# A change to a kernel

A Trainium2 kernel in raw Bass. Each change is traced through the code before it is run; then its result is given, and at the end why.

## The inputs

From the reference program:

~~~python
kernel_name = 'mk_conv_preact_d4_conv_nchw64_r2_b1ac08'
~~~

The reference program's inputs, by name, type and shape:

~~~text
x: float32 [32, 32, 56, 56]
L0_conv_W: float32 [56, 56]
L1_conv_spatial_weight: float32 [25]
L2_conv_w: float32 [1, 1, 3]
L3_conv_temperature: float32 [4, 1, 1]
L3_conv_w_qkv: float32 [160, 32]
L3_conv_w_dw3: float32 [160, 1, 3, 3]
L3_conv_w_dw5: float32 [160, 1, 5, 5]
L3_conv_w_dw7: float32 [160, 1, 7, 7]
L3_conv_w_fuse: float32 [160, 480]
L3_conv_b_fuse: float32 [160]
L3_conv_w_proj: float32 [32, 32]
~~~

## The kernel

This version passes the check below. Parts that the changes do not touch are left out, as marked.

~~~python
from contextlib import ExitStack
from itertools import chain
import numpy as np
import concourse.bass as bass
from concourse import mybir
B, C, H, W = 32, 32, 56, 56
N = H * W
P = 128
TB = P // C
T = B // TB
CS = C // 2
UB = P // CS
U = B // UB
# ... lines 14 to 17 left out
XPN = WP * WP + 4
# ... lines 19 to 26 left out
NP = 4
# ... lines 28 to 56 left out
def pair_views(buf, piece, unit):
    base, nb, sb, j0, ng, sg, w, d = piece
    u = unit
    if sg == 0:
        if sb == 0:
            lo = (base + j0) * u
            return buf[:, lo:lo + w * u], buf[:, lo + d * u:lo + (d + w) * u]
        r = buf[:, base * u:(base + nb * sb) * u].rearrange("p (b r) -> p b r", r=sb * u)
        return r[:, :, j0 * u:(j0 + w) * u], r[:, :, (j0 + d) * u:(j0 + d + w) * u]
    if sb == 0:
        r = buf[:, (base + j0) * u:(base + j0 + ng * sg) * u].rearrange(
            "p (g two k) -> p g two k", two=2, k=w * u)
        return r[:, :, 0, :], r[:, :, 1, :]
    r = buf[:, base * u:(base + nb * sb) * u].rearrange("p (b r) -> p b r", r=sb * u)
    r = r[:, :, j0 * u:(j0 + ng * sg) * u].rearrange("p b (g two k) -> p b g two k", two=2, k=w * u)
    return r[:, :, :, 0, :], r[:, :, :, 1, :]
def packed_view(buf, at, piece, unit):
    _, nb, sb, _, ng, sg, w, _ = piece
    r = buf[:, at * unit:(at + size(piece)) * unit]
    if sg == 0:
        return r if sb == 0 else r.rearrange("p (b k) -> p b k", b=nb)
    if sb == 0:
        return r.rearrange("p (g k) -> p g k", g=ng)
    return r.rearrange("p (b g k) -> p b g k", b=nb, g=ng)
def placed(stages):
    out, at = [], 0
    for pieces in stages:
        rows, here = [], 0
        for piece in pieces:
# ... lines 86 to 92 left out
    for rows in stages:
        first, second = [], []
        for piece, at in rows:
# ... lines 96 to 117 left out
def touched(lot):
    base = set()
    for (at, nb, sb, j0, ng, sg, w, d), _ in lot:
# ... lines 121 to 127 left out
ROW_NET, ROW_PAIRS = placed(network(N))
# ... lines 129 to 132 left out
LOT_TMP = max(at + max(sum(size(x) for x, _ in second) for _, second in part)
              for (_, at), part in zip(LOT_AT, (ROW_LOTS[:LAST_LEVEL], ROW_LOTS[LAST_LEVEL:])))
for q, (first, second) in enumerate(ROW_LOTS):
    assert sum(size(x) for x, _ in first + second) == ROW_NET[q][2]
# ... lines 137 to 139 left out
IMG_NET, IMG_PAIRS = placed(network(H))
TMP = max(max(n for _, _, n in ROW_NET), W * max(n for _, _, n in IMG_NET))
# ... lines 142 to 144 left out
def program(nc, x, wdct_t, keep, ident_in, same_batch, same_head, shifts, sw, gate_w, temp,
# ... lines 146 to 148 left out
    ctx = ExitStack()
    with ctx:
        img = nc.dram_tensor("img", (2, B, N), f32).ap()
        ydct = nc.dram_tensor("ydct", (B, 2, N), f32).ap()
        x3d = nc.dram_tensor("x3d", (B * C, N), f32).ap()
# ... lines 154 to 159 stand in the diff
        x3_t = x3d.rearrange("(t p) n -> t p n", p=P)
        xpad_t = xpad.rearrange("(t p) n -> t p n", p=P)
        prod_t = prodd.rearrange("(t p) n -> t p n", p=P)
        ydct_t = ydct.rearrange("(t b) c n -> t b c n", b=TB)
        xpad_u = xpad.rearrange("(u b c) n -> u b c n", b=UB, c=C)
        def sb(name, shape, dt=f32):
            return ctx.enter_context(nc.sbuf_tensor(name, shape, dt))
        arena = sb("arena", [P, ARENA])
        masks = sb("masks", [P, 4, TMP], u8)
# ... lines 169 to 177 left out
        psum = ctx.enter_context(nc.psum_tensor("psum", [P, 8, 512], f32))
        def take(state, cols):
            at = state[0]
            state[0] += cols
# ... lines 182 to 190 stand in the diff
        def end_round(eng, name):
# ... lines 192 to 203 stand in the diff
            link(nc.vector.scalar_tensor_tensor(out=spare, in0=spare, scalar=-0.5, in1=square,
# ... lines 205 to 216 stand in the diff
        diag = take(st, 25 * P).rearrange("p (k m) -> p k m", k=25)
        ones4 = take(st, P)
# ... lines 219 to 237 left out
        def setup_sync(sp):
            for dst, src in ((ident[:, :], ident_in), (ones4, same_batch), (head1[:, :], same_head), (wdct[0:H, :], wdct_t),
                             (swc, sw), (gwc, gate_w), (shf, shifts.rearrange("j p m -> p j m")),
                             (tempc[:, :], temp), (keep_f[0:H].rearrange("p (c i j) -> p c i j", c=2, i=8), keep)):
                sp.dma_start(dst, src).then_inc(s_const, 16)
            for g, (c0, cn) in enumerate(parts):
                for j in range(3):
                    sp.dma_start(fz[g][0:cn, j, :], fuse_t[j * O + c0:j * O + c0 + cn, :]).then_inc(s_const, 16)
# ... lines 246 to 332 left out
        def setup_tensor(pe):
            pe.wait_ge(s_const, 16 * CONSTS)
            pe.wait_ge(s_img, 32)
            for i in range(8):
                if i >= 4:
                    pe.wait_ge(s_dct1c, i - 3)
# ... lines 339 to 341 left out
                last.then_inc(s_dct1, 1)
            for i in range(8):
                pe.wait_ge(s_dct1c, i + 1)
                if i >= 4:
                    pe.wait_ge(s_dct2c, i - 3)
# ... lines 347 to 349 left out
                last.then_inc(s_dct2, 1)
            pe.wait_ge(s_taps, 1)
            for g in range(NG):
                if g >= 4:
                    pe.wait_ge(s_wcp, g - 3)
                mm = []
                for j in range(4):
                    dx = 4 * (g % 2) + j
                    if dx < 7:
                        for q, (_, cn) in enumerate(parts):
                            mm.append((wqz[q][0:cn, j, :], fs[q][0:cn, (g // 2) * 7 + dx, :]))
                for n, (a, b) in enumerate(mm):
# ... lines 362 to 374 stand in the diff
        xt = [take(st, N) for _ in range(2)]
        yt = take(st, N)
        xn = [take(st, HP * HP).rearrange("p (h w) -> p h w", w=HP) for _ in range(2)]
        rn = take(st, HP * HP).rearrange("p (h w) -> p h w", w=HP)
        EH = H // 2 + R1
# ... lines 380 to 398 left out
        a_init_done = sem("a_init")
# ... lines 400 to 642 left out
        def a_round_vector(dve, k, ends, starts):
            steps = Chain(dve)
            def beside():
# ... lines 646 to 650 left out
                if starts:
                    yield from a_start_vector(steps, 1 - k)
            a_vector(steps, k, beside())
            end_round(dve, "dve")
        def a_round_tensor(pe, ends, starts):
            a_tensor(pe, ends, starts)
# ... lines 657 to 662 stand in the diff
        st = [0]
        bin_ = take(st, XPN)
        bx = take(st, XPN)
        bini, bxi = (v[:, 0:WP * WP].rearrange("p (h w) -> p h w", w=WP)[:, R3:R3 + H, R3:R3 + W] for v in (bin_, bx))
        bk = [take(st, N), take(st, N)]
        SI = len(IMG_NET)
        def turned(v):
            return v.rearrange("p (h w) -> p w h", w=W)
        def b_load(sp, u, dst, loaded):
            for b in range(UB):
                sp.dma_start(dst[CS * b:CS * b + CS, :], xpad_u[u, b, 0:CS]).then_inc(loaded, 16)
        def b_begin(sp):
            b_load(sp, 0, bin_, b_in)
            b_load(sp, 0, bx, b_out)
        def b_sync(sp, u, beside, more=True):
            count = [0] * 4
            for d in range(2):
                for s, (at, _, n) in enumerate(IMG_NET):
                    q = d * SI + s
                    sp.wait_ge(b_mk, q + 1)
                    sp.dma_start(img_masks[2 * u + d, :, at * W:(at + n) * W], masks[:, q % 4, 0:n * W]).then_inc(b_mst[q % 4], 16)
                    count[q % 4] += 1
                    if q == 2:
                        sp.wait_ge(b_out, 16 * UB)
                    if q % 3 == 2:
                        next(beside, None)
                    if q == 5 and more:
                        sp.wait_ge(b_cp, 1)
                        sp.sem_clear(b_in)
                        b_load(sp, u + 1, bin_, b_in)
            sp.wait_ge(b_xp, 1)
            sp.sem_clear(b_out)
            for b in range(UB):
                sp.dma_start(xpad_u[u, b, 0:CS], bx[CS * b:CS * b + CS, :]).then_inc(b_out, 16)
            for _ in beside:
                pass
            for i in range(4):
                sp.wait_ge(b_mst[i], 16 * count[i])
            if not more:
                sp.wait_ge(b_out, 16 * UB)
        def unpaired(rows, n):
            free = set(range(n))
            for (base, nb, sb_, j0, ng, sg, w, d), _ in rows:
                for b in range(nb):
                    for g in range(ng):
                        for i in range(w):
                            low = base + b * sb_ + j0 + g * sg + i
                            free -= {low, low + d}
# ... lines 711 to 717 left out
        def b_scalar(act, beside):
            act.wait_ge(b_in, 16 * UB)
            nc.scalar.activation(img3(bk[0]), bini, ACT.Copy).then_inc(b_cp, 1)
            for d in range(2):
                if d == 1:
                    act.wait_ge(b_hi, SI)
                    act.wait_ge(b_cp, SI + 1)
                    nc.scalar.activation(img3(bk[0]), turned(bk[SI % 2]), ACT.Copy).then_inc(b_cp, 1)
                for s, (_, rows, _) in enumerate(IMG_NET):
                    q = d * SI + s
                    act.wait_ge(b_cp, q + 1 + d)
                    if s:
                        act.wait_ge(b_hi, q)
                    src, dst = bk[s % 2], bk[1 - s % 2]
                    runs = unpaired(rows, H)
                    for i, (lo, hi) in enumerate(runs):
                        ins = nc.scalar.activation(dst[:, W * lo:W * hi], src[:, W * lo:W * hi], ACT.Copy)
                    if runs:
                        ins.then_inc(b_cp, 1)
                    else:
                        act.sem_inc(b_cp, 1)
                    if q % 3 == 2:
                        next(beside, None)
            act.wait_ge(b_hi, 2 * SI)
            act.wait_ge(b_cp, 2 * SI + 2)
            act.wait_ge(b_out, 16 * UB)
            nc.scalar.activation(bxi, turned(bk[SI % 2]), ACT.Copy).then_inc(b_xp, 1)
            for _ in beside:
                pass
        def b_vector(dve):
            for d in range(2):
                for s, (_, rows, _) in enumerate(IMG_NET):
# ... lines 750 to 756 left out
                    for piece, at in rows:
                        lo, hi = pair_views(src, piece, W)
                        last = nc.vector.tensor_tensor(packed_view(masks[:, q % 4, :], at, piece, W), lo, hi, ALU.is_gt)
                    last.then_inc(b_mk, 1)
                    for op, side in ((ALU.min, 0), (ALU.max, 1)):
                        for piece, at in rows:
                            lo, hi = pair_views(src, piece, W)
                            last = nc.vector.tensor_tensor(pair_views(dst, piece, W)[side], lo, hi, op)
                    last.then_inc(b_hi, 1)
        st = [0]
        pay, vrow = [None, None], [None, None]
# ... lines 768 to 770 left out
        ptmp = take(st, NP * LOT_TMP)
        vtmp = take(st, TMP)
        WS_AT = st[0]
        SLOTS = 4
        SR = len(ROW_NET)
# ... lines 776 to 778 left out
        c_sems = [*c_in, c_mm, c_ev]
# ... lines 780 to 783 left out
        st = [WS_AT]
        cx = [[take(st, CSPAN).rearrange("p (h w) -> p h w", w=WP) for _ in range(TB)] for _ in range(2)]
        xpad_tb = xpad.rearrange("(t b c) n -> t b c n", b=TB, c=C)
        def c_sync(sp, t, chunks, pace):
            def load(i):
                at = CROWS * WP * chunks[i]
                for b in range(TB):
                    for j in range(4):
                        sp.dma_start(cx[i % 2][b][C * j:C * j + C].rearrange("p h w -> p (h w)"),
                                     xpad_tb[t, b, :, at + j:at + j + CSPAN]).then_inc(c_in[i % 2], 16)
            for i in range(2):
                load(i)
            for i in range(2, len(chunks)):
                for _ in range(NWD * pace):
                    yield
                sp.wait_ge(c_mm, NWD * (i - 1))
                load(i)
        def c_tensor(pe, chunks):
            n = 0
            for i in range(len(chunks)):
                pe.wait_ge(c_in[i % 2], 16 * 4 * TB * (i // 2 + 1))
                for w in range(NWD):
                    if n >= C_BANKS:
                        pe.wait_ge(c_ev, n + 1 - C_BANKS)
                    for g in range(NG):
                        y0, x0 = g // 2, 4 * (g % 2)
                        for b in range(TB):
                            last = nc.tensor.matmul(psum[C * b:C * b + C, n % C_BANKS, 0:CROWS * W],
                                                    wt[:, g, C * w:C * w + C],
                                                    cx[i % 2][b][:, y0:y0 + CROWS, x0:x0 + W], start=(g == 0),
# ... lines 814 to 823 stand in the diff
                    act.wait_ge(c_mm, n + 1)
                    nc.scalar.activation(dst[:, 448 * r:448 * r + 448], psum[:, n % C_BANKS, 0:448],
                                         ACT.Identity, bias=bias[:, w:w + 1]).then_inc(c_ev, 1)
                    n += 1
                    for _ in range(pace):
                        yield
        d_vcp, d_vlo, d_vhi, d_mk = sem("d_vcp"), sem("d_vlo"), sem("d_vhi"), sem("d_mk")
        d_cp, d_lo, d_hi = ([sem(f"d_{n}{k}") for k in range(2)] for n in ("cp", "lo", "hi"))
        d_mst = [sem(f"d_mst{i}") for i in range(4)]
        d_sems = [d_vcp, d_vlo, d_vhi, d_mk, *d_cp, *d_lo, *d_hi, *d_mst]
# ... lines 834 to 841 left out
        def d_sync(sp, t, beside):
            count = [0] * 4
            for q, (at, _, n) in enumerate(ROW_NET):
                sp.wait_ge(d_mk, q + 1)
                sp.dma_start(row_masks[t, :, at:at + n], masks[:, q % 4, 0:n]).then_inc(d_mst[q % 4], 16)
                count[q % 4] += 1
                if q:
                    for _ in range(SLOTS):
                        next(beside, None)
            for _ in beside:
                pass
            for i in range(4):
                sp.wait_ge(d_mst[i], 16 * count[i])
        def d_scalar(act, b, beside):
# ... lines 856 to 885 left out
        def d_vector(dve, b, beside):
# ... lines 887 to 895 left out
            def lower_v(q):
                for piece, at in ROW_NET[q][1]:
                    lo, hi = pair_views(vrow[b], piece, 1)
                    last = nc.vector.tensor_tensor(lo, packed_view(vtmp, at, piece, 1), hi, ALU.min)
                last.then_inc(d_vlo, 1)
            def upper_v(q):
                dve.wait_ge(d_vlo, q + 1)
                for piece, at in ROW_NET[q][1]:
                    hi = pair_views(vrow[b], piece, 1)[1]
                    last = nc.vector.tensor_tensor(hi, packed_view(vtmp, at, piece, 1), hi, ALU.max)
                last.then_inc(d_vhi, 1)
            def lower(q, k):
# ... lines 908 to 910 left out
                for piece, at, _ in lot_rows(q, k):
                    lo, hi = pair_views(pay[b], piece, NP)
                    last = nc.vector.copy_predicated(lo, wide_mask(q, piece, at), hi)
                last.then_inc(d_lo[k], 1)
            def upper(q, k):
                dve.wait_ge(d_lo[k], q + 1)
                for piece, at, here in lot_rows(q, k):
                    hi = pair_views(pay[b], piece, NP)[1]
                    last = nc.vector.copy_predicated(hi, wide_mask(q, piece, at), packed_view(ptmp, here, piece, NP))
                last.then_inc(d_hi[k], 1)
# ... lines 921 to 923 left out
            for s in range(SR):
# ... lines 925 to 932 left out
                next(beside, None)
# ... lines 934 to 937 left out
                    upper_v(s + 1)
# ... lines 939 to 949 stand in the diff
        eqt = [take(st, NM * P).rearrange("p (k m) -> p k m", m=P) for _ in range(2)]
# ... lines 951 to 963 left out
        def out1_segment(b, boxed, f):
            if boxed:
                return pay[b].rearrange("p (f n w) -> p f n w", f=NF, w=NP)[:, f, :, 0]
            return pay[b].rearrange("p (n f w) -> p f n w", f=NF, w=NP)[:, f, :, 0]
        class Pace:
            def __init__(self):
                self.at = 0
            def to(self, slot):
# ... lines 972 to 985 stand in the diff
                nc.scalar.activation(ekt[0:TC, 4 * g:4 * g + 4, :],
                                     psum[0:TC, n % 2, 0:512].rearrange("p (a m) -> p a m", m=P),
                                     ACT.Copy).then_inc(e["trc"], 1)
            def queries(a, f, g):
# ... lines 990 to 994 left out
                nc.scalar.activation(eqt[f % 2][0:TC, m[0]:m[-1] + 1, :],
                                     psum[0:TC, n % 2, 0:P * len(m)].rearrange("p (a m) -> p a m", m=P),
                                     ACT.Copy).then_inc(e["trc"], 1)
            def weights(a, f):
# ... lines 999 to 1002 left out
                nc.scalar.activation(ept[:, 4 * f:4 * f + 4, :],
                                     psum[:, 4 + n % 2, :].rearrange("p (a m) -> p a m", m=P),
                                     ACT.Copy).then_inc(e["ptc"], 1)
            for a in range(2):
                base = E_NEXT * a
# ... lines 1008 to 1019 left out
                if a:
                    for n in range(8):
                        yield from pace.to(base + E_ROOT + n)
                        act.wait_ge(e["o"], n + 1)
                        nc.scalar.activation(out1_segment(b, True, n // 2)[:, 392 * (n % 2):392 * (n % 2) + 392],
                                             psum[:, 6 + n % 2, 0:392], ACT.Copy).then_inc(e["oc"], 1)
# ... lines 1026 to 1041 left out
                for f in range(NF):
# ... lines 1043 to 1048 left out
                    if f + 2 < NF:
                        for g in range(2):
                            yield from pace.to(base + E_SEGS + E_SEG * f + 1 + g)
                            queries(a, f + 2, g)
# ... lines 1053 to 1060 stand in the diff
                ins.then_inc(e["ch"], 1)
                dve.wait_ge(e["ch"], done[0])
            for a in range(2):
                base = E_NEXT * a
                yield from pace.to(base + E_RECIP)
# ... lines 1066 to 1087 left out
            dve.wait_ge(e["oc"], 8)
            for n in range(8):
                yield from pace.to(E_NEXT + E_OUT + n)
                dve.wait_ge(e["o"], 9 + n)
                f, h = n // 2, n % 2
# ... lines 1093 to 1100 stand in the diff
                def turn(i, blocks):
                    n = count[0]
                    if n >= 2:
                        pe.wait_ge(e["trc"], n - 1)
                    for j, (f, m) in enumerate(blocks):
# ... lines 1106 to 1159 left out
        st = [NWD * N + NP * (N + LOT_TMP)]
# ... lines 1161 to 1194 left out
        def back_vector(dve, net, unit, bufs, tmps, q0=0):
            for i, (_, rows, _) in enumerate(reversed(net)):
                q = q0 + i
                for w in range(2):
                    dve.wait_ge(f_cp[w], q + 1)
                    dve.wait_ge(f_mld[w][q % 4], 16 * (q // 4 + 1))
                    for piece, at in rows:
                        lo, hi = pair_views(bufs[w], piece, unit)
                        last = nc.vector.copy_predicated(lo, packed_view(fm[w][q % 4], at, piece, unit), hi)
                    last.then_inc(f_lo[w], 1)
                for w in range(2):
                    dve.wait_ge(f_lo[w], q + 1)
                    for piece, at in rows:
                        lo, hi = pair_views(bufs[w], piece, unit)
# ... lines 1209 to 1211 left out
        st = [NWD * N]
# ... lines 1213 to 1216 left out
        uws = [arena[:, WS_AT + N * i:WS_AT + N * (i + 1)] for i in range(2)]
        u_late = [pay[1][:, N * w:N * (w + 1)] for w in range(NP)]
        u_x3 = [*uws, vrow[1]]
        u_pr = [utmp[:, 0:N], utmp[:, N:2 * N]]
        u_ld, u_in = [sem(f"u_ld{w}") for w in range(NP)], sem("u_in")
        u_first_sems = [*u_ld, u_in]
        u_raw, u_mk = sem("u_raw"), sem("u_mk")
        u_cp, u_lo, u_hi = ([sem(f"u_{n}{k}") for k in range(2)] for n in ("cp", "lo", "hi"))
# ... lines 1225 to 1235 stand in the diff
            pace = Pace()
            for w in range(NP):
# ... lines 1238 to 1244 stand in the diff
                yield from pace.to(12 + 12 * w)
                act.wait_ge(u_ld[w], 16)
                nc.scalar.activation(tile_of(w), uws[w % 2], ACT.Copy).then_inc(u_in, 1)
        def u_sync(sp, r, beside):
            for i in range(SR):
                at, _, n = ROW_NET[SR - 1 - i]
# ... lines 1251 to 1279 stand in the diff
            if r == 0:
                for w in range(NP):
                    sp.wait_ge(u_ld[w], 16)
        def u_scalar(act, r, beside):
            def braid(i):
                act.wait_ge(u_raw, 16 * NP * (i + 1))
# ... lines 1286 to 1288 left out
                nc.scalar.activation(um[i % 3][:, 0:NP * n].rearrange("p (n w) -> p w n", w=NP), masks[:, :, 0:n],
                                     ACT.Copy).then_inc(u_mk, 1)
            def keep(i, k):
                q = SR - 1 - i
                if i:
                    act.wait_ge(u_hi[k], i)
                    if q == LAST_LEVEL - 1 or k == 0:
                        act.wait_ge(u_hi[1 - k], i)
                for piece, _, here in lot_rows(q, k):
                    last = nc.scalar.activation(packed_view(utmp, here, piece, NP), pair_views(uw, piece, NP)[0],
                                                ACT.Copy)
                last.then_inc(u_cp[k], 1)
# ... lines 1301 to 1328 left out
        def u_vector(dve, beside):
            def move(i, k, side):
                q = SR - 1 - i
                for piece, at, here in lot_rows(q, k):
                    lo, hi = pair_views(uw, piece, NP)
# ... lines 1334 to 1368 left out
        st = [0]
        gin = [take(st, N) for _ in range(2)]
        gx = [take(st, N) for _ in range(2)]
        st = [NWD * N]
# ... lines 1373 to 1388 left out
        def g_sync(sp, r, more):
            for q, _ in enumerate(back_masks(sp, g_order(r))):
# ... lines 1391 to 1394 left out
                if q == 8 and more:
                    for w in range(2):
                        sp.wait_ge(f_turn, w + 1)
                        sp.sem_clear(g_ld[w])
# ... lines 1399 to 1401 left out
            for w in range(2):
                sp.wait_ge(f_add, w + 1)
                for b in range(UB):
                    sp.dma_start(out_r[r, w, b, 0:CS], gx[w][CS * b:CS * b + CS, :]).then_inc(f_st[w], 16)
            for w in range(2):
                sp.wait_ge(f_st[w], 16 * UB)
                sp.sem_clear(f_st[w])
        def g_scalar(act):
            for w in range(2):
                act.wait_ge(g_ld[w], 16 * UB)
                nc.scalar.activation(img3(gw[0][w]), turned(gin[w]), ACT.Copy).then_inc(f_turn, 1)
            back_scalar(act, IMG_NET, W, gw[0], gtmp, lambda a, w: a.wait_ge(f_turn, w + 1))
            for w in range(2):
                act.wait_ge(f_hi[w], SI)
                nc.scalar.activation(img3(gw[1][w]), turned(gw[0][w]), ACT.Copy).then_inc(f_turn, 1)
# ... lines 1417 to 1423 left out
                nc.vector.tensor_tensor(gx[w], gx[w], gw[1][w], ALU.add).then_inc(f_add, 1)
        block = ctx.enter_context(nc.Block())
# ... lines 1426 to 1431 stand in the diff
            close_round(sp, setup_sems)
            close_round(sp, [a_init_done])
            a_sync(sp, None, 0, 0)
            close_round(sp, a_sems)
            a_sync(sp, None, 1, 1)
            close_round(sp, a_sems)
            with sp.Fori(0, (T - 2) // 2) as i:
                for k in range(2):
                    a_sync(sp, i * 2 + k, i * 2 + k + 2, k)
                    close_round(sp, a_sems)
            for t in (T - 2, T - 1):
                a_sync(sp, t, None, t % 2)
                close_round(sp, a_sems)
            b_begin(sp)
            b_sync(sp, 0, iter(()))
            close_round(sp, b_sems)
# ... lines 1448 to 1461 stand in the diff
            close_round(sp, u_sems)
            g_begin(sp)
            with sp.Fori(0, GR - 1) as r:
                g_sync(sp, r, True)
                close_round(sp, f_sems)
            g_sync(sp, GR - 1, False)
            close_round(sp, f_sems + g_ld)
        @block.gpsimd
        def _(pool):
# ... lines 1471 to 1474 left out
            with pool.Fori(0, (T - 2) // 2):
                for k in range(2):
# ... lines 1477 to 1484 stand in the diff
                end_round(pool, "pool")
        @block.scalar
        def _(act):
# ... lines 1488 to 1496 left out
            a_round_scalar(act, (T - 1) % 2, True, False)
            a_end_scalar(act)
            end_round(act, "act")
            b_scalar(act, iter(()))
            end_round(act, "act")
# ... lines 1502 to 1514 stand in the diff
            u_scalar(act, 1, iter(()))
            end_round(act, "act")
            with act.Fori(0, GR):
# ... lines 1518 to 1520 left out
        def _(dve):
# ... lines 1522 to 1532 left out
            a_round_vector(dve, (T - 1) % 2, True, False)
            for _ in a_end_vector(Chain(dve), (T - 1) % 2):
                pass
            end_round(dve, "dve")
# ... lines 1537 to 1549 stand in the diff
            u_vector(dve, iter(()))
            end_round(dve, "dve")
            with dve.Fori(0, GR):
# ... lines 1553 to 1555 left out
        def _(pe):
# ... lines 1557 to 1563 left out
            with pe.Fori(0, (T - 2) // 2):
                for k in range(2):
                    a_round_tensor(pe, True, True)
            a_round_tensor(pe, True, False)
            a_gate_tensor(pe)
            end_round(pe, "pe")
            end_round(pe, "pe")
# ... lines 1571 to 1584 stand in the diff
            end_round(pe, "pe")
            u_tensor(pe)
            end_round(pe, "pe")
            with pe.Fori(0, GR):
                end_round(pe, "pe")
def kernel(**inputs):
# ... lines 1591 to 1593 left out
    rows = np.arange(P)
# ... lines 1595 to 1628 left out
~~~

## The check

Each version is built for the chip and then run in the instruction-level simulator with its race detector on. The run must end, and the outputs must be finite and agree with the reference within bounds. A version can fail by a data race, a semaphore race, a deadlock, NaN or inf, wrong values, a read of memory that it has not written, or a refusal by the build. The simulator fills memory that was never written with NaN and refuses most reads of bytes that still belong to an earlier tile. The race detector takes semaphore waits and drains, with what follows from them, as order. Queue order serves between TensorE's matmuls and transposes, except in the row-tile case below; on another engine it does not order a compute instruction's write after an earlier compute instruction's read, whatever the distance. It also counts as data races, when nothing orders them, two engines on one PSUM bank and 32-partition quadrant, reads included; two matmuls from different row tiles of one tiling mode into one bank and quadrant; and two Pool instructions in which different Q7 cores both read or both write the same 16 partitions, the cores being counted from each operand's start partition. A wait on an engine's compute instruction covers its earlier compute instructions. Most reads of SBUF or PSUM bytes last written under another tensor's name are refused, padding included.

## Change 1, to the kernel above

~~~diff
--- before.py
+++ after.py
@@ -154,6 +154,10 @@
         xpad = nc.dram_tensor("xpad", (B * C, XPN), f32).ap()
         prodd = nc.dram_tensor("prodd", (B * C, N), f32).ap()
         rd = nc.dram_tensor("rd", (B * C, N), f32).ap()
+        payd = nc.dram_tensor("payd", (P * N, NP), f32).ap()
+        posd = nc.dram_tensor("posd", (P, N), mybir.dt.uint32).ap()
+        vsd = nc.dram_tensor("vsd", (P, N), f32).ap()
+        payq = nc.dram_tensor("payq", (P, N * NP), f32).ap()
         row_masks = nc.dram_tensor("row_masks", (T, P, ROW_PAIRS), u8).ap()
         img_masks = nc.dram_tensor("img_masks", (U * 2, P, IMG_PAIRS * W), u8).ap()
         x_t = x.rearrange("(t p) n -> t p n", p=P)
@@ -182,9 +186,10 @@
             assert state[0] <= ARENA, state
             return arena[:, at:at + cols]
         sems = {}
-        def sem(name):
+        early = ctx.enter_context(ExitStack())
+        def sem(name, scope=ctx):
             if name not in sems:
-                sems[name] = ctx.enter_context(nc.semaphore(name))
+                sems[name] = scope.enter_context(nc.semaphore(name))
             return sems[name]
         round_done = sem("round_done")
         go = {n: sem("go_" + n) for n in ("pe", "act", "dve", "pool")}
@@ -192,12 +197,12 @@
             eng.drain().then_inc(round_done, 1)
             eng.wait_ge(go[name], 1)
             eng.sem_clear(go[name])
-        def close_round(sp, used):
-            sp.wait_ge(round_done, len(go))
+        def close_round(sp, used, names=("pe", "act", "dve", "pool")):
+            sp.wait_ge(round_done, len(names))
             for s in used:
                 sp.sem_clear(s)
             sp.sem_clear(round_done)
-            for n in go:
+            for n in names:
                 sp.sem_inc(go[n], 1)
         def newton(link, root, square, spare):
             link(nc.vector.tensor_tensor(spare, root, root, ALU.mult))
@@ -205,12 +210,12 @@
                                                 op0=ALU.mult, op1=ALU.mult))
             link(nc.vector.scalar_tensor_tensor(out=root, in0=spare, scalar=1.5, in1=root,
                                                 op0=ALU.add, op1=ALU.mult))
-        s_const, s_rows, s_imgw, s_img, s_ydct = (sem(n) for n in (
+        s_const, s_rows, s_imgw, s_img, s_ydct = (sem(n, early) for n in (
             "s_const", "s_rows", "s_imgw", "s_img", "s_ydct"))
-        s_chain, s_sq_in, s_sq_out = sem("s_chain"), sem("s_sq_in"), sem("s_sq_out")
-        s_dct1, s_dct1c, s_dct2, s_dct2c = (sem(n) for n in ("s_dct1", "s_dct1c", "s_dct2", "s_dct2c"))
-        s_taps, s_wmm, s_wcp = sem("s_taps"), sem("s_wmm"), sem("s_wcp")
-        s_zero, s_norm = sem("s_zero"), sem("s_norm")
+        s_chain, s_sq_in, s_sq_out = sem("s_chain", early), sem("s_sq_in", early), sem("s_sq_out", early)
+        s_dct1, s_dct1c, s_dct2, s_dct2c = (sem(n, early) for n in ("s_dct1", "s_dct1c", "s_dct2", "s_dct2c"))
+        s_taps, s_wmm, s_wcp = sem("s_taps", early), sem("s_wmm", early), sem("s_wcp", early)
+        s_zero, s_norm = sem("s_zero", early), sem("s_norm", early)
         setup_sems = [s_const, s_rows, s_imgw, s_img, s_ydct, s_chain, s_sq_in, s_sq_out,
                       s_dct1, s_dct1c, s_dct2, s_dct2c, s_taps, s_wmm, s_wcp, s_zero, s_norm]
         st = [0]
@@ -362,13 +367,13 @@
                     last = nc.tensor.matmul(psum[:, g % 4, 0:O], a, b, start=(n == 0), stop=(n == len(mm) - 1))
                 last.then_inc(s_wmm, 1)
         CONSTS = 9 + 2 * 6 + 8 + TB * (1 + NWD)
-        a_x, a_y, a_st3, a_stp = sem("a_x"), sem("a_y"), sem("a_st3"), sem("a_stp")
-        a_ch, a_sqi, a_sqo, a_norm = sem("a_ch"), sem("a_sqi"), sem("a_sqo"), sem("a_norm")
-        a_sq, a_n2, a_n2e, a_nrm, a_nt = sem("a_sq"), sem("a_n2"), sem("a_n2e"), sem("a_nrm"), sem("a_nt")
-        a_wide, a_rt, a_rni, a_sp = sem("a_wide"), sem("a_rt"), sem("a_rni"), sem("a_sp")
-        a_g0, a_q, a_pr, a_dot, a_s, a_g, a_acc, a_half = (sem(n) for n in (
+        a_x, a_y, a_st3, a_stp = sem("a_x", early), sem("a_y", early), sem("a_st3", early), sem("a_stp", early)
+        a_ch, a_sqi, a_sqo, a_norm = sem("a_ch", early), sem("a_sqi", early), sem("a_sqo", early), sem("a_norm", early)
+        a_sq, a_n2, a_n2e, a_nrm, a_nt = sem("a_sq", early), sem("a_n2", early), sem("a_n2e", early), sem("a_nrm", early), sem("a_nt", early)
+        a_wide, a_rt, a_rni, a_sp = sem("a_wide", early), sem("a_rt", early), sem("a_rni", early), sem("a_sp", early)
+        a_g0, a_q, a_pr, a_dot, a_s, a_g, a_acc, a_half = (sem(n, early) for n in (
             "a_g0", "a_q", "a_pr", "a_dot", "a_s", "a_g", "a_acc", "a_half"))
-        a_yv, a_yc, a_e, a_x3, a_xp = sem("a_yv"), sem("a_yc"), sem("a_e"), sem("a_x3"), sem("a_xp")
+        a_yv, a_yc, a_e, a_x3, a_xp = sem("a_yv", early), sem("a_yc", early), sem("a_e", early), sem("a_x3", early), sem("a_xp", early)
         a_sems = [a_x, a_y, a_st3, a_stp, a_ch, a_sqi, a_sqo, a_norm, a_sq, a_n2, a_n2e, a_nrm, a_nt, a_wide, a_rt,
                   a_rni, a_sp, a_g0, a_q, a_pr, a_dot, a_s, a_g, a_acc, a_half, a_yv, a_yc, a_e, a_x3, a_xp]
         st = [a_free]
@@ -657,6 +662,7 @@
             end_round(pe, "pe")
         def a_round_pool(pool):
             end_round(pool, "pool")
+        early.close()
         b_in, b_out, b_mst = sem("b_in"), sem("b_out"), [sem(f"b_mst{i}") for i in range(4)]
         b_cp, b_mk, b_hi, b_xp = sem("b_cp"), sem("b_mk"), sem("b_hi"), sem("b_xp")
         b_sems = [*b_mst, b_cp, b_mk, b_hi, b_xp]
@@ -814,10 +820,12 @@
                                                     stop=(g == NG - 1), tile_position=(0, C * b))
                     last.then_inc(c_mm, 1)
                     n += 1
-        def c_scalar(act, b, chunks, pace):
+        def c_scalar(act, b, chunks, pace, free=None):
             n = 0
             for _ in range(2 * pace):
                 yield
+            if free is not None:
+                act.wait_ge(free, 16 * 2)
             for r in chunks:
                 for w in range(NWD):
                     dst = vrow[b] if w == NP else word(b, w)
@@ -939,11 +947,122 @@
                 next(beside, None)
             for _ in beside:
                 pass
+        s_pos, s_pay = sem("s_pos"), sem("s_pay")
+        p_st, p_ix, p_gat, p_out, p_done = (sem("p_st"), [sem(f"p_ix{k}") for k in range(2)], [sem(f"p_gat{k}") for k in range(2)],
+                                            [sem(f"p_out{k}") for k in range(2)], sem("p_done"))
+        GC = 49
+        spos = ptmp[:, 0:N]
+        stmp = ptmp[:, N:N + TMP]
+        upos = pay[0][:, 0:N].bitcast(mybir.dt.uint32)
+        st = [WS_AT + 8448]
+        gix = [take(st, GC).bitcast(mybir.dt.uint32) for _ in range(2)]
+        gout = [take(st, GC * NP) for _ in range(2)]
+        def s_sync(sp, t, beside):
+            sp.dma_start(payd.rearrange("(p n) w -> p (n w)", p=P), pay[0]).then_inc(s_pay, 16)
+            d_sync(sp, t, beside)
+            sp.wait_ge(s_pay, 16)
+        def s_scalar(act, beside):
+            def keep(q):
+                if q:
+                    act.wait_ge(d_vhi, q)
+                for piece, at in ROW_NET[q][1]:
+                    last = nc.scalar.activation(packed_view(vtmp, at, piece, 1), pair_views(vrow[0], piece, 1)[0],
+                                                ACT.Copy)
+                last.then_inc(d_vcp, 1)
+                if q:
+                    act.wait_ge(d_hi[0], q)
+                for piece, at in ROW_NET[q][1]:
+                    last = nc.scalar.activation(packed_view(stmp, at, piece, 1), pair_views(spos, piece, 1)[0],
+                                                ACT.Copy)
+                last.then_inc(d_cp[0], 1)
+            act.wait_ge(s_pos, 1)
+            keep(0)
+            for s in range(SR):
+                if s + 1 < SR:
+                    keep(s + 1)
+                for _ in range(SLOTS):
+                    next(beside, None)
+            for _ in beside:
+                pass
+        def s_vector(dve):
+            dve.wait_ge(s_pos, 1)
+            for q in range(SR):
+                rows = ROW_NET[q][1]
+                dve.wait_ge(d_vcp, q + 1)
+                if q >= 4:
+                    dve.wait_ge(d_mst[q % 4], 16 * (q // 4))
+                for piece, at in rows:
+                    last = nc.vector.tensor_tensor(packed_view(masks[:, q % 4, :], at, piece, 1),
+                                                   packed_view(vtmp, at, piece, 1), pair_views(vrow[0], piece, 1)[1],
+                                                   ALU.is_gt)
+                last.then_inc(d_mk, 1)
+                for piece, at in rows:
+                    lo, hi = pair_views(vrow[0], piece, 1)
+                    last = nc.vector.tensor_tensor(lo, packed_view(vtmp, at, piece, 1), hi, ALU.min)
+                last.then_inc(d_vlo, 1)
+                dve.wait_ge(d_vlo, q + 1)
+                for piece, at in rows:
+                    hi = pair_views(vrow[0], piece, 1)[1]
+                    last = nc.vector.tensor_tensor(hi, packed_view(vtmp, at, piece, 1), hi, ALU.max)
+                last.then_inc(d_vhi, 1)
+                dve.wait_ge(d_cp[0], q + 1)
+                dve.wait_ge(d_mk, q + 1)
+                for piece, at in rows:
+                    lo, hi = pair_views(spos, piece, 1)
+                    last = nc.vector.copy_predicated(lo, packed_view(masks[:, q % 4, :], at, piece, 1), hi)
+                last.then_inc(d_lo[0], 1)
+                dve.wait_ge(d_lo[0], q + 1)
+                for piece, at in rows:
+                    hi = pair_views(spos, piece, 1)[1]
+                    last = nc.vector.copy_predicated(hi, packed_view(masks[:, q % 4, :], at, piece, 1),
+                                                     packed_view(stmp, at, piece, 1))
+                last.then_inc(d_hi[0], 1)
+            dve.wait_ge(s_pay, 16)
+            dve.wait_ge(d_hi[0], SR)
+            nc.vector.tensor_copy(upos, spos)
+        def s_pool(pool):
+            nc.gpsimd.iota(spos, pattern=[[1, N]], base=0, channel_multiplier=N,
+                           allow_small_or_imprecise_dtypes=True).then_inc(s_pos, 1)
+        def p_pool(pool):
+            pool.dma_start(posd, upos).then_inc(p_st, 16)
+            pool.dma_start(vsd, vrow[0]).then_inc(p_st, 16)
+            pool.wait_ge(p_st, 16 * 2)
+            for k in range(2):
+                pool.dma_start(gix[k], posd[:, GC * k:GC * k + GC]).then_inc(p_ix[k], 16)
+            def leave(c):
+                k = c % 2
+                pool.wait_ge(p_gat[k], 16 * GC * (c // 2 + 1))
+                at = GC * NP * c
+                pool.dma_start(payq[:, at:at + GC * NP], gout[k]).then_inc(p_out[k], 16)
+                if c + 2 < N // GC:
+                    at = GC * (c + 2)
+                    pool.dma_start(gix[k], posd[:, at:at + GC]).then_inc(p_ix[k], 16)
+            for c in range(N // GC):
+                k = c % 2
+                pool.wait_ge(p_ix[k], 16 * (c // 2 + 1))
+                if c >= 2:
+                    pool.wait_ge(p_out[k], 16 * (c // 2))
+                for j in range(GC):
+                    nc.gpsimd.indirect_dma_start(
+                        gout[k][:, NP * j:NP * j + NP], None, payd,
+                        bass.IndirectOffsetOnAxis(ap=gix[k][:, j:j + 1], axis=0)).then_inc(p_gat[k], 16)
+                if c:
+                    leave(c - 1)
+            leave(N // GC - 1)
+            for k in range(2):
+                pool.wait_ge(p_out[k], 16 * (N // GC // 2))
+            pool.dma_reset()
+            for x in (*p_ix, *p_gat, *p_out):
+                pool.sem_clear(x)
+            pool.sem_inc(p_done, 1)
         E_ROOT, E_RECIP, E_SCALE, E_TR, E_SEG, E_SEGS, E_OUT, E_NEXT = 8, 14, 16, 24, 8, 40, 76, 68
         E_LAST = E_NEXT + E_OUT + 12
         E_NAMES = ("ssq", "rt", "rn", "sc", "tr", "trc", "a", "am", "ex", "p", "pt", "ptc", "o", "oc", "st", "ch")
         es = {n: sem("e_" + n) for n in E_NAMES}
         e_sems = list(es.values())
+        hs = {n: sem("h_" + n) for n in E_NAMES}
+        h_ld = sem("h_ld")
+        h_sems = [*hs.values(), h_ld, p_st, p_done]
         st = [WS_AT]
         ekt = take(st, NF * NM * P).rearrange("p (k m) -> p k m", m=P)
         eo = ekt.rearrange("p k m -> p (k m)")[:, 0:N]
@@ -972,14 +1091,33 @@
                 while self.at < slot:
                     self.at += 1
                     yield
-        def e_sync(sp, t):
+        def padded(steps, slots):
+            at = 0
+            for _ in steps:
+                at += 1
+                yield
+            assert at <= slots
+            for _ in range(slots - at):
+                yield
+        def h_load_sync(sp):
+            sp.wait_ge(p_done, 1)
+            sp.dma_start(pay[0], payq).then_inc(h_ld, 16)
+            sp.dma_start(vrow[0], vsd).then_inc(h_ld, 16)
+            return
+            yield
+        def h_load_scalar(act):
+            act.wait_ge(h_ld, 16 * 2)
+            return
+            yield
+        E_SLOTS = E_LAST + 4
+        def e_sync(sp, t, e=es):
             pace = Pace()
             yield from pace.to(E_LAST)
-            sp.wait_ge(es["oc"], 16)
-            sp.dma_start(prod_t[t], eo).then_inc(es["st"], 16)
-            sp.wait_ge(es["st"], 16)
-        def e_scalar(act, b):
-            e, pace = es, Pace()
+            sp.wait_ge(e["oc"], 16)
+            sp.dma_start(prod_t[t], eo).then_inc(e["st"], 16)
+            sp.wait_ge(e["st"], 16)
+        def e_scalar(act, b, e=es):
+            pace = Pace()
             def keys(a, g):
                 n = TRS * a + g
                 act.wait_ge(e["tr"], n + 1)
@@ -1053,8 +1191,8 @@
             yield from pace.to(E_NEXT + E_SEGS + E_SEG * NF)
             weights(1, NF - 1)
             yield from pace.to(E_LAST + 4)
-        def e_vector(dve, b):
-            e, pace = es, Pace()
+        def e_vector(dve, b, e=es):
+            pace = Pace()
             done = [0]
             def link(ins):
                 done[0] += 1
@@ -1093,8 +1231,7 @@
                 nc.vector.tensor_tensor(segment(eo, False, f)[:, 392 * h:392 * h + 392], psum[:, 6 + n % 2, 0:392],
                                         out1_segment(b, False, f)[:, 392 * h:392 * h + 392],
                                         ALU.mult).then_inc(e["oc"], 1)
-        def e_tensor(pe, b):
-            e = es
+        def e_tensor(pe, b, e=es):
             kt = ekt.rearrange("p (f m) c -> p f m c", m=NM)
             for a in range(2):
                 count = [TRS * a]
@@ -1225,11 +1362,9 @@
         u_mm, u_ev, u_add = sem("u_mm"), sem("u_ev"), sem("u_add")
         u_x, u_rst, u_ost = [sem(f"u_x{i}") for i in range(3)], [sem(f"u_rst{i}") for i in range(2)], sem("u_ost")
         u_sems = [*u_ld, u_in, u_raw, u_mk, *u_cp, *u_lo, *u_hi, u_mm, u_ev, u_add, *u_x, *u_rst, u_ost]
-        prod_t4 = prodd.rearrange("(r w p) n -> r w p n", w=NP, p=P)
-        x3_t4 = x3d.rearrange("(r w p) n -> r w p n", w=NP, p=P)
-        row_masks_t4 = row_masks.rearrange("(r w) p n -> r w p n", w=NP)
-        rd_t4 = rd.rearrange("(r w b c) n -> r w b c n", w=NP, b=TB, c=C)
-        out_t4 = out.rearrange("(r w b c) n -> r w b c n", w=NP, b=TB, c=C)
+        U_TILES = [[1, 2, 3, 4], [5, 6, 7, 0]]
+        rd_t = rd.rearrange("(t b c) n -> t b c n", b=TB, c=C)
+        out_t = out.rearrange("(t b c) n -> t b c n", b=TB, c=C)
         def tile_of(w):
             return uw.rearrange("p (n w) -> p n w", w=NP)[:, :, w]
         def u_first_sync(sp):
@@ -1238,7 +1373,7 @@
                 if w >= 2:
                     yield from pace.to(8 + 12 * w)
                     sp.wait_ge(u_in, w - 1)
-                sp.dma_start(uws[w % 2], prod_t4[0, w]).then_inc(u_ld[w], 16)
+                sp.dma_start(uws[w % 2], prod_t[U_TILES[0][w]]).then_inc(u_ld[w], 16)
         def u_first_scalar(act):
             pace = Pace()
             for w in range(NP):
@@ -1251,29 +1386,29 @@
                 if i:
                     sp.wait_ge(u_mk, i)
                 for w in range(NP):
-                    sp.dma_start(masks[:, w, 0:n], row_masks_t4[r, w, :, at:at + n]).then_inc(u_raw, 16)
+                    sp.dma_start(masks[:, w, 0:n], row_masks[U_TILES[r][w], :, at:at + n]).then_inc(u_raw, 16)
                 for _ in range(SLOTS):
                     next(beside, None)
                 if i == 60:
                     for _ in beside:
                         pass
                     for w in range(3):
-                        sp.dma_start(u_x3[w], x3_t4[r, w]).then_inc(u_x[w], 16)
+                        sp.dma_start(u_x3[w], x3_t[U_TILES[r][w]]).then_inc(u_x[w], 16)
                     if r == 0:
                         for w in range(NP):
-                            sp.dma_start(u_late[w], prod_t4[1, w]).then_inc(u_ld[w], 16)
+                            sp.dma_start(u_late[w], prod_t[U_TILES[1][w]]).then_inc(u_ld[w], 16)
                     else:
                         g_load(sp, 0)
             for w in range(NP):
                 sp.wait_ge(u_ev, 7 * (w + 1))
                 for b in range(TB):
-                    sp.dma_start(rd_t4[r, w, b, 0:CS], u_pr[w % 2][C * b:C * b + CS, :]).then_inc(u_rst[w % 2], 16)
+                    sp.dma_start(rd_t[U_TILES[r][w], b, 0:CS], u_pr[w % 2][C * b:C * b + CS, :]).then_inc(u_rst[w % 2], 16)
                 sp.wait_ge(u_add, 7 * (w + 1))
                 for b in range(TB):
-                    sp.dma_start(out_t4[r, w, b, CS:C], u_x3[w % 3][C * b + CS:C * b + C, :]).then_inc(u_ost, 16)
+                    sp.dma_start(out_t[U_TILES[r][w], b, CS:C], u_x3[w % 3][C * b + CS:C * b + C, :]).then_inc(u_ost, 16)
                 if w == 0:
                     sp.wait_ge(u_ost, 16 * TB)
-                    sp.dma_start(u_x3[0], x3_t4[r, 3]).then_inc(u_x[0], 16)
+                    sp.dma_start(u_x3[0], x3_t[U_TILES[r][3]]).then_inc(u_x[0], 16)
             for i in range(2):
                 sp.wait_ge(u_rst[i], 16 * 2 * TB)
             sp.wait_ge(u_ost, 16 * NP * TB)
@@ -1426,6 +1561,7 @@
         GR = U // 2
         CHUNKS = range(CCH)
         C_FIRST = [(0, 1, 2), (3, 4), (5, 6)]
+        LONG = ("pe", "act", "dve")
         @block.sync
         def _(sp):
             setup_sync(sp)
@@ -1448,14 +1584,19 @@
             for u in range(1, U):
                 b_sync(sp, u, c_sync(sp, 0, C_FIRST[u - 1], 1), more=(u < U - 1))
                 close_round(sp, b_sems + c_sems)
-            d_sync(sp, 0, c_sync(sp, 1, CHUNKS, SLOTS))
-            close_round(sp, d_sems + c_sems)
-            with sp.Fori(0, (T - 2) // 2) as i:
-                for k in (1, 2):
+            s_sync(sp, 0, c_sync(sp, 1, CHUNKS, SLOTS))
+            close_round(sp, d_sems + c_sems + [s_pos, s_pay])
+            d_sync(sp, 1, c_sync(sp, 2, CHUNKS, SLOTS))
+            close_round(sp, d_sems + c_sems, LONG)
+            with sp.Fori(0, (T - 4) // 2) as i:
+                for k in (2, 3):
                     d_sync(sp, i * 2 + k, chain(e_sync(sp, i * 2 + (k - 1)), c_sync(sp, i * 2 + (k + 1), CHUNKS, SLOTS)))
-                    close_round(sp, d_sems + e_sems + c_sems)
-            d_sync(sp, T - 1, chain(e_sync(sp, T - 2), u_first_sync(sp)))
-            close_round(sp, d_sems + e_sems + u_first_sems)
+                    close_round(sp, d_sems + e_sems + c_sems, LONG)
+            d_sync(sp, T - 2, chain(e_sync(sp, T - 3), c_sync(sp, T - 1, CHUNKS, SLOTS)))
+            close_round(sp, d_sems + e_sems + c_sems, LONG)
+            d_sync(sp, T - 1, chain(padded(e_sync(sp, T - 2), E_SLOTS), h_load_sync(sp),
+                                    padded(e_sync(sp, 0, hs), E_SLOTS), u_first_sync(sp)))
+            close_round(sp, d_sems + e_sems + h_sems + u_first_sems, LONG)
             u_sync(sp, 0, e_sync(sp, T - 1))
             close_round(sp, e_sems + u_sems)
             u_sync(sp, 1, iter(()))
@@ -1477,8 +1618,11 @@
                     a_round_pool(pool)
             a_round_pool(pool)
             end_round(pool, "pool")
-            with pool.Fori(0, U + T):
+            with pool.Fori(0, U):
                 end_round(pool, "pool")
+            s_pool(pool)
+            end_round(pool, "pool")
+            p_pool(pool)
             end_round(pool, "pool")
             end_round(pool, "pool")
             with pool.Fori(0, GR):
@@ -1502,13 +1646,18 @@
             for u in range(1, U):
                 b_scalar(act, c_scalar(act, 0, C_FIRST[u - 1], 1))
                 end_round(act, "act")
-            d_scalar(act, 0, c_scalar(act, 1, CHUNKS, SLOTS))
+            s_scalar(act, c_scalar(act, 1, CHUNKS, SLOTS))
             end_round(act, "act")
-            with act.Fori(0, (T - 2) // 2):
-                for k in (1, 0):
+            d_scalar(act, 1, c_scalar(act, 0, CHUNKS, SLOTS, p_st))
+            end_round(act, "act")
+            with act.Fori(0, (T - 4) // 2):
+                for k in (0, 1):
                     d_scalar(act, k, chain(e_scalar(act, 1 - k), c_scalar(act, 1 - k, CHUNKS, SLOTS)))
                     end_round(act, "act")
-            d_scalar(act, 1, chain(e_scalar(act, 0), u_first_scalar(act)))
+            d_scalar(act, 0, chain(e_scalar(act, 1), c_scalar(act, 1, CHUNKS, SLOTS)))
+            end_round(act, "act")
+            d_scalar(act, 1, chain(padded(e_scalar(act, 0), E_SLOTS), h_load_scalar(act),
+                                   padded(e_scalar(act, 0, hs), E_SLOTS), u_first_scalar(act)))
             end_round(act, "act")
             u_scalar(act, 0, e_scalar(act, 1))
             end_round(act, "act")
@@ -1537,13 +1686,17 @@
             with dve.Fori(0, U):
                 b_vector(dve)
                 end_round(dve, "dve")
-            d_vector(dve, 0, iter(()))
+            s_vector(dve)
             end_round(dve, "dve")
-            with dve.Fori(0, (T - 2) // 2):
-                for k in (1, 0):
+            d_vector(dve, 1, iter(()))
+            end_round(dve, "dve")
+            with dve.Fori(0, (T - 4) // 2):
+                for k in (0, 1):
                     d_vector(dve, k, e_vector(dve, 1 - k))
                     end_round(dve, "dve")
-            d_vector(dve, 1, e_vector(dve, 0))
+            d_vector(dve, 0, e_vector(dve, 1))
+            end_round(dve, "dve")
+            d_vector(dve, 1, chain(padded(e_vector(dve, 0), E_SLOTS), e_vector(dve, 0, hs)))
             end_round(dve, "dve")
             u_vector(dve, e_vector(dve, 1))
             end_round(dve, "dve")
@@ -1571,14 +1724,19 @@
             for u in range(1, U):
                 c_tensor(pe, C_FIRST[u - 1])
                 end_round(pe, "pe")
-            c_tensor(pe, CHUNKS)
-            end_round(pe, "pe")
-            with pe.Fori(0, (T - 2) // 2):
-                for k in (1, 0):
+            for _ in range(2):
+                c_tensor(pe, CHUNKS)
+                end_round(pe, "pe")
+            with pe.Fori(0, (T - 4) // 2):
+                for k in (0, 1):
                     e_tensor(pe, 1 - k)
                     c_tensor(pe, CHUNKS)
                     end_round(pe, "pe")
+            e_tensor(pe, 1)
+            c_tensor(pe, CHUNKS)
+            end_round(pe, "pe")
             e_tensor(pe, 0)
+            e_tensor(pe, 0, hs)
             end_round(pe, "pe")
             e_tensor(pe, 1)
             u_tensor(pe)
~~~

### Trace

1. Hunks in order.
- DRAM scratch `payd`, `posd`, `vsd`, `payq` added.
- `sem(name, scope=ctx)` with an `early` stack. `close_round` gains `names`, which sets both the awaited count and which `go` semaphores are raised.
- Setup and phase-a semaphores move into `early`, closed before `b_in` is made.
- `c_scalar` gains `free`, a wait for 32.
- New `s_sync/s_scalar/s_vector/s_pool` (sort of tile 0 with positions in `ptmp`), `p_pool` (gathers on the Pool queue), `p_*`, `h_*` semaphores, `gix`, `gout`.
- The e functions take `e=es`; `padded`, `h_load_sync` and `h_load_scalar` are added.
- The u phase picks tiles through `U_TILES`.
- `LONG = ("pe", "act", "dve")`, and the round sequences of all five queues are rewritten.

2. Early semaphores. Can a reused semaphore hold an old value? `close_round(sp, setup_sems)` and `close_round(sp, a_sems)` clear them after every engine's drain and before `go` is raised. `a_init_done` stays in `ctx`, since `a_init_done = sem("a_init")` is unchanged. All early names in the a and setup lists are cleared before phase b, so reuse begins at 0.

3. Sort round. T = 8 from B = 32, TB = 4; U = 4. `s_pool` writes `spos` by iota with base 0, step 1, channel multiplier 3136, then raises `s_pos`. ACT and DVE both wait `s_pos` 1. The largest index is 401407, below 2^24, so fp32 carries it exactly. `keep(q)` waits `d_vhi` q and `d_hi[0]` q before overwriting `vtmp` and `stmp`. For q = 0 no earlier reader exists. For q = 1, `d_vhi` ≥ 1 covers the value reads, and `d_hi[0]` ≥ 1 covers the position reads of `stmp`. DVE's lower step at q waits `d_cp[0]` q+1. DVE's `is_gt` reads of q are earlier than the `d_vlo` increment on the same engine, and `d_vlo` q+1 is waited before the max. Masks at q = 4 wait `d_mst[0]` 16, which is the first store of that slot.

4. Does `upos` overwrite `pay[0]` while it is being stored? `upos` aliases `pay[0][:, 0:N]`, and `payd` is loaded from `pay[0]`. `dve.wait_ge(s_pay, 16)` precedes `nc.vector.tensor_copy(upos, spos)`, and `d_hi[0]` SR precedes it too. The fp32-to-uint32 copy yields integer row numbers. Closed.

5. Pool after the sort round. `pool.dma_start(posd, upos)` and `vsd` from `vrow[0]` take `p_st` to 32, while ACT in round 1 runs `c_scalar(act, 0, CHUNKS, SLOTS, p_st)`. Its `act.wait_ge(free, 16 * 2)` stands before the first write to word(0, w) or `vrow[0]`. DVE's round-1 work uses `pay[1]`. The lend of that memory is ordered.

6. Gather loop, N // GC = 64 chunks. c = 0: wait `p_ix[0]` 16, then 49 gathers. c = 1: wait `p_ix[1]` 16, 49 gathers, then `leave(0)` waits `p_gat[0]` 784, stores `payq` columns 0:196 and reloads `gix[0]`. c = 2: waits `p_ix[0]` 32 and `p_out[0]` 16 before rewriting `gout[0]`. c = 63: `p_ix[1]` 512, `p_out[1]` 496. At the end both `p_out` reach 512. Full counts are awaited each time, as the Trainium skill's DMA page requires for a shared completion count. Whether `WS_AT + 8448` clears the cx and e areas rests on sizes in left-out lines.

7. Who counts Pool at round ends? `end_round` issues `eng.drain().then_inc(round_done, 1)` and then waits for its `go`. Pool's queue after the sort is `p_pool(pool)`, `end_round`, `end_round`, then the GR rounds. SP's rounds after the sort are: tile 1 (LONG), four in the loop with (T - 4) // 2 = 2 trips (LONG), tile 6 (LONG), tile 7 (LONG), u 0 (all four), u 1 (all four), then the GR g rounds (all four). So Pool's first `end_round` after `p_pool` is meant for u 0. Is Pool held back until u 0 begins?

8. The end of `p_pool` reads `pool.sem_inc(p_done, 1)`. The next Pool instruction is the drain with `round_done` +1. Nothing waits between them: Pool waits `go["pool"]` only after that increment. In the tile 7 round, SP executes `h_load_sync`, with `sp.wait_ge(p_done, 1)`, so Pool is past the gathers at the latest in the middle of that LONG round. The increment of `round_done` thus falls in the tile 7 round or in an earlier LONG round.

9. Follow the counts. `close_round(sp, ..., LONG)` does `sp.wait_ge(round_done, 3)`. With Pool's increment present, {pool, pe, act} meets 3 while DVE has not drained; so do other triples. The wait can be met by different increments. The following `sp.sem_clear(round_done)` is likewise unordered with the unwaited member's increment, and with Pool's: `p_done` orders only what precedes it, not the later drain.

10. Could Pool's increment land after the tile 7 clear, as intended? SP still has the whole `padded(e_sync(sp, 0, hs), E_SLOTS)` with a wait for `oc` 16 and later mask steps to run, while Pool has only a drain. In practice it lands before the clear and is erased. If the increments of pe, act and dve have all landed before that clear too, u 0 then waits for `round_done` 4 and receives only pe, act and dve, while Pool sits on `go_pool` with its increment spent. That would be a hang at u 0, following the semaphore fault.

11. Remaining places. `h_load_sync` writes `pay[0]` after tile 6's `e_sync` waited `oc` 16 and `st` 16, so the old tile's reads are done. ACT waits `h_ld` 32 before the hs pass. `prod_t[0]` is stored in the tile 7 round, and tile 7's product is waited in u 0's beside, drained at i == 60 before `u_late` loads `U_TILES[1]` = 5, 6, 7, 0. Each tile appears once in `U_TILES`. These hold.

12. Weighing. The `round_done` count is unsound on every schedule: Pool's drain increments it inside a LONG round that expects exactly three engines, and no wait separates it from SP's wait and clear. The race detector meets this at a LONG close, tile 7 at the latest. A hang at u 0 can come afterwards. Forecast: a semaphore race on `round_done`, with deadlock as the second choice.

Verdict before the run: it fails with a semaphore race (chance of passing: 4 in 100).

### Result

The version failed with a semaphore race.

~~~text
SemaphoreRace: Pool (I-15374) increments semaphore 100:round_done from 0 to 1 but is not ordered after SP (I-1712), which cleared it: on hardware the increment may land before that and be discarded.
~~~

## Trying a fix

Steps 7 to 9 found this: the message's Pool I-15374 takes semaphore 100, round_done, from 0 to 1 with nothing ordering it after SP's clear I-1712. Pool's drain after `p_pool(pool)` must wait until SP has closed the last LONG round; `go["pool"]` can carry that signal.

~~~diff
--- before.py
+++ after.py
@@ -1598,4 +1598,5 @@
                                     padded(e_sync(sp, 0, hs), E_SLOTS), u_first_sync(sp)))
             close_round(sp, d_sems + e_sems + h_sems + u_first_sems, LONG)
+            sp.sem_inc(go["pool"], 1)
             u_sync(sp, 0, e_sync(sp, T - 1))
             close_round(sp, e_sems + u_sems)
@@ -1624,4 +1625,6 @@
             end_round(pool, "pool")
             p_pool(pool)
+            pool.wait_ge(go["pool"], 1)
+            pool.sem_clear(go["pool"])
             end_round(pool, "pool")
             end_round(pool, "pool")
~~~

SP raises `go["pool"]` only after the tile 7 clear, so Pool's increment belongs to u 0, whose close awaits four. Pool clears the signal before its drain, so the u 0 release starts from 0, and `p_done` orders the extra raise after Pool's earlier clear. The remaining risk is a fault in the second e pass or the u phase that the race hid, or a space overlap resting on left-out sizes. Chance of passing: 82 in 100.

The patched version produced NaN or inf.

~~~text
NonfiniteError: rd has 50176 nan elements, 100%
~~~

### A second try, on top of the first

The round_done race is gone; another fault it hid now shows. The message reports 50176 NaN elements in `rd`, 100%. That is CS * N = 16 * 3136, likely one load of `g_load(sp, 0)`, whose lines are left out. `u_sync` issues it at i == 60 of r == 1, while the stores to `rd_t` follow the mask loop. GR = 2 g rounds cover 32 batches, so g round 0 likely needs batches 0 to 15, tiles 0 to 3. Change 1's `U_TILES` puts tile 0 last in u 1, so its part of `rd` is unwritten at that load. Tiles 0 to 3 must be finished in u 0. Their products are ready: `u_first_sync` follows `e_sync(sp, 0, hs)`, which awaits `st` 16. Reordering the list keeps the early load.

~~~diff
--- before.py
+++ after.py
@@ -1363,5 +1363,5 @@
         u_x, u_rst, u_ost = [sem(f"u_x{i}") for i in range(3)], [sem(f"u_rst{i}") for i in range(2)], sem("u_ost")
         u_sems = [*u_ld, u_in, u_raw, u_mk, *u_cp, *u_lo, *u_hi, u_mm, u_ev, u_add, *u_x, *u_rst, u_ost]
-        U_TILES = [[1, 2, 3, 4], [5, 6, 7, 0]]
+        U_TILES = [[0, 1, 2, 3], [4, 5, 6, 7]]
         rd_t = rd.rearrange("(t b c) n -> t b c n", b=TB, c=C)
         out_t = out.rearrange("(t b c) n -> t b c n", b=TB, c=C)
~~~

u 0 now stores `rd` for tiles 0 to 3 and waits for `u_rst` before its close, so the early load in u 1 reads written data. `prod_t[0]` is awaited before `u_first_sync` loads it, and tile 7's product is awaited before `u_late`. Counts and space stay the same. The risk is that the NaN came from a stored `u_pr`, which also has 50176 elements per DMA, or that the gathered tile 0 is wrong. Chance of passing: 86 in 100.

The patched version passed the check.

The check passes: the `rd` NaN went with the order of `U_TILES`, which bears out the guess at the left-out `g_load`. This cures both faults, though the patched version was not run on a chip. It gives up loading tile 0's product late. "Tiles 0 to 3 must be finished in u 0" is too strong: issuing `g_load(sp, 0)` once SP has waited for the full counts of u 1's stores to `rd_t` would also serve, at the cost of its overlap.

## Why change 1 failed

The message gives the first rule: an increment meant to count after a clear of its semaphore must be ordered after that clear. Before the change every engine joined every round, and each `go` wait put the next increment after the last clear. A chip could be harmed (not run): by the code, an increment lost leaves the first u round waiting for 4 with only three to come, and an increment landing inside a LONG round counts toward its 3.

The second rule comes from the check: the simulator fills memory that was never written with NaN, so a load of `rd` has to follow the stores of every tile it takes. Before the change u 0 took tiles 0 to 3, by `rearrange("(r w b c) n -> r w b c n", w=NP, ...)`, and its close stood between their stores and the load in u 1.

The trace in hindsight. The forecast was right. Steps 7 to 9 decided it: Pool does not wait for `go` before its increment, and the LONG clears are unordered with it.

Step 8, "falls in the tile 7 round or in an earlier LONG round", is false as a certainty: `p_done` precedes the drain, so nothing printed puts the increment before the tile 7 clear. Step 12 repeats it in "on every schedule: Pool's drain increments it inside a LONG round"; what holds on every schedule is only that no wait orders the increment after the LONG clears. Step 12, "The race detector meets this at a LONG close", is false: the message reports it at Pool's own increment, after a clear already made.

Step 11 checked that `U_TILES` names each tile once and that the products are ready, but not who reads `rd` in u 1; the second fault lay there. Step 9's early-met wait and step 10's hang were not seen in a run; the added wait on `go["pool"]` removes both. The recounted gather numbers (784, 512, 496, 401407) hold. Step 6 left the place of `gix` to left-out lines; the patched version passed with that place unchanged.

To carry over. When one engine is taken out of a shared round barrier for some rounds, check that its next increment of the barrier's semaphore waits for something raised after the last clear it skipped; a done signal sent by that engine does not order it. When tiles are processed in a new order, check also that each later reader, above all one that loads early, still comes after the tiles it takes.
